# A change to a kernel

A Trainium2 kernel in raw Bass. Each change is traced through the code before it is run; then its result is given, and at the end why.

## The inputs

From the reference program:

~~~python
kernel_name = 'mk_recurrent_d1_jaxref_r8_281d79'
~~~

The reference program's inputs, by name, type and shape:

~~~text
L0_attn_x: float32 [16, 256, 128]
L0_attn_Wq: float32 [128, 128]
L0_attn_Aq: float32 [128, 8]
L0_attn_Bq: float32 [8, 128]
L0_attn_Wk: float32 [128, 128]
L0_attn_Ak: float32 [128, 8]
L0_attn_Bk: float32 [8, 128]
L0_attn_Wv: float32 [128, 128]
L0_attn_Av: float32 [128, 8]
L0_attn_Bv: float32 [8, 128]
L0_attn_Wp: float32 [128, 128]
L0_ffn_W1: float32 [8, 128, 512]
L0_ffn_b1: float32 [8, 512]
L0_ffn_W2: float32 [8, 512, 128]
L0_ffn_b2: float32 [8, 128]
L0_ffn_Wr: float32 [128, 8]
L0_ffn_br: float32 [8]
~~~

## The kernel

This version passes the check below. Parts that the changes do not touch are left out, as marked.

~~~python
from contextlib import ExitStack
import numpy as np
import concourse.bass as bass
import concourse.mybir as mybir
F32 = mybir.dt.float32
BF16 = mybir.dt.bfloat16
I32 = mybir.dt.int32
U32 = mybir.dt.uint32
ALU = mybir.AluOpType
ACT = mybir.ActivationFunctionType
AX = mybir.AxisListType
P = 128
NB, T, D = 16, 256, 128
NT = NB * T // P
H, DH = 16, 8
NP = H // 2
BLK = 64
NBLK = T // BLK
RANK = 8
LORA_SCALE = 16 / RANK
E, HID = 8, 512
VL = BLK
NC_H = HID // P
W2, NB1, CROW = HID, HID + NC_H * D, HID + NC_H * D + NC_H
WB = CROW + D
SLOT_TILES = (NB * T + E * (P - 1)) // P
# ... lines 27 to 38 stand in the diff
NX = len(XT)
XT_OF = {b: m for m, (b0, b1) in enumerate(XT) for b in range(b0, b1)}
NORM_VEC, NORM_ACT = (0, 1), (2, 4, 5)
NORM_POOL = tuple(n for n in range(NT) if n not in NORM_VEC + NORM_ACT)
UNITS = ([(3, (p, p + 1)) for p in range(0, NP, 2)] + [(2, (p, p + 1)) for p in range(0, NP, 2)]
         + [(1, tuple(range(p, p + 4))) for p in (0, 4)] + [(0, tuple(range(NP)))])
NU = len(UNITS)
# ... lines 46 to 52 left out
AHEAD = 4
TURN_O, PROJECT, TURN_MAX, TURN_BACK, VALUES_OF, OUT = 1, 1, 2, 3, 3, 4
# ... lines 55 to 57 left out
TILES_AT = {place: tuple(t for t, at in enumerate(PLACES) if at == place) for place in PLACES}
QUADS = (SLOT_TILES + 3) // 4
# ... lines 60 to 68 stand in the diff
CHUNK = 4
CHUNKS = NT // CHUNK
# ... lines 71 to 76 left out
def bank_uses():
# ... lines 78 to 92 left out
    for i in range(NB):
        for g, units in enumerate(GROUPS):
# ... lines 95 to 122 left out
            if (i, g) in TURN_AT:
                act.append(("rows", TURN_AT[i, g]))
# ... lines 125 to 128 left out
                    vec.append(("y", t - 1))
    vec.append(("o_tok", NB - 1))
# ... lines 131 to 142 stand in the diff
            return ctx.enter_context(nc.sbuf_tensor(name, shape, dt))
        def sem(name):
            return ctx.enter_context(nc.semaphore(name))
        banks = [ctx.enter_context(nc.psum_tensor(f"bank{i}", [P, 512], F32)) for i in range(8)]
        vec_bank, act_bank, pv_bank = banks[0:4], banks[4:7], banks[7]
# ... lines 148 to 156 left out
        ident_b = cb[:, 2 * BLK:2 * BLK + P]
        before_b = cb[:, 2 * BLK + P:2 * BLK + 2 * P]
        later_b = cb[:, 2 * BLK + 2 * P:2 * BLK + 2 * P + 2 * (NT + 1) * E].rearrange("p (h c) -> p h c", h=2)
        one_b = cb[:, 2 * BLK + 2 * P + 2 * (NT + 1) * E:2 * BLK + 2 * P + 2 * (NT + 1) * E + 1]
        dense = sb("dense", [P, 4 * P + E])
        w_raw = dense[:, 0:3 * P].rearrange("p (n d) -> p n d", n=3)
        wp_sb = dense[:, 3 * P:4 * P]
# ... lines 164 to 170 stand in the diff
        b1_sb = sb("b1_sb", [P, E, NC_H])
        b1_cols = sb("b1_cols", [P, E, NC_H, E])
        zeros = sb("zeros", [P, D])
        x_all = sb("x_all", [P, NT, D])
        xn_all = sb("xn_all", [P, NT, D])
        xnT_all = sb("xnT_all", [P, NB, T])
        s_all = xnT_all[:, :, :].rearrange("p b (j d) -> p (b j) d", d=D)
        stats = sb("stats", [P, NT, 6])
# ... lines 179 to 185 stand in the diff
        r32 = sb("r32", [P, 4, NT])
        r8 = sb("r8", [P, 8, E])
        r8i = sb("r8i", [P, 2, E], I32)
        slot_of = sb("slot_of", [P, NT], U32)
# ... lines 190 to 204 stand in the diff
        o2T = sb("o2T", [P, 2 * P])
        w_all = sb("w_all", [P, E, WB])
        w_slots = sb("w_slots", [P, 3, WB])
# ... lines 208 to 214 stand in the diff
        y_tok = xn_all
# ... lines 216 to 222 stand in the diff
            w_done xs_in0 xs_in1 y_out0 y_out1 y_out2
            gathered0 gathered1 gathered2 gathered3 gathered4 gathered5 gathered6 gathered7 tanh_done gate_done gated_done
            added added_vec last_done stored""".split()
        S = {n: sem(n) for n in names}
        vec_full, vec_empty = ([sem(f"vec_{n}{k}") for k in range(4)] for n in ("full", "empty"))
        act_full, act_empty = ([sem(f"act_{n}{k}") for k in range(3)] for n in ("full", "empty"))
        def wait(eng, name, value):
            if value > 0:
                eng.wait_ge(S[name], value)
# ... lines 232 to 234 left out
        def wait_vec_full(eng, *key):
            k, use = VEC[key]
            eng.wait_ge(vec_full[k], use + 1)
            return vec_bank[k], vec_empty[k]
        def wait_act_full(eng, *key):
            k, use = ACTS[key]
            eng.wait_ge(act_full[k], use + 1)
            return act_bank[k], act_empty[k]
        def wait_vec_emptied(eng, *key):
            k, use = VEC[key]
            eng.wait_ge(vec_empty[k], use + 1)
# ... lines 246 to 251 stand in the diff
            def load_x(c, n0, n1):
                sp.dma_start(x_all[:, n0:n1, :], x_tiles[:, n0:n1, :]).then_inc(S[f"x_in{c}"], 16)
            load_x(0, 0, 4)
            sp.dma_start(cf[:, :], const_f32).then_inc(S["ident_in"], 16)
            load_x(1, 4, 8)
            sp.dma_start(cb[:, :], const_bf16).then_inc(S["masks_in"], 16)
# ... lines 258 to 287 stand in the diff
            def load_rows(q):
                tiles = min(4, SLOT_TILES - 4 * q)
                if q == 0:
                    sp.wait_ge(S["scattered"], 16 * NT)
                if q >= 2:
                    k, use = ACTS["rows", q - 2]
                    sp.wait_ge(act_full[k], use + 1)
                sp.dma_start(xs_slot[:, q % 2, 0:tiles, :],
                             xs_dram[4 * q * P:(4 * q + tiles) * P].rearrange("(j p) d -> p j d", p=P)).then_inc(S[f"xs_in{q % 2}"], 16)
            def store_y(t):
                wait_vec_emptied(sp, "y", t)
                sp.dma_start(y_dram[t * P:(t + 1) * P, :], y_slot[:, t % 3, :]).then_inc(S[f"y_out{t % 3}"], 16)
            def store_out(c):
                if c < POOL_ADDS:
                    sp.wait_ge(S["added"], c + 1)
                else:
                    sp.wait_ge(S["added_vec"], c + 1 - POOL_ADDS)
                tiles = slice(CHUNK * c, CHUNK * (c + 1))
                sp.dma_start(out_tiles[:, tiles, :], y_tok[:, tiles, :]).then_inc(S["stored"], 16)
# ... lines 307 to 319 stand in the diff
                    if (i, g) in ROWS_AT:
                        load_rows(ROWS_AT[i, g])
# ... lines 322 to 329 left out
            sp.wait_ge(S["added_vec"], CHUNKS - POOL_ADDS)
            sp.dma_start(out_tiles[:, NT - 4:NT - 2, :], y_tok[:, NT - 4:NT - 2, :]).then_inc(S["stored"], 16)
            sp.wait_ge(S["last_done"], 1)
            sp.dma_start(out_tiles[:, NT - 2:NT, :], y_tok[:, NT - 2:NT, :]).then_inc(S["stored"], 16)
            sp.wait_ge(S["stored"], (CHUNKS + 1) * 16)
        @block.gpsimd
        def _(pool):
# ... lines 337 to 342 stand in the diff
            for r in range(2):
# ... lines 344 to 353 stand in the diff
                for n in range(n0, n1):
                    pool.indirect_dma_start(xs_dram[:, :], bass.IndirectOffsetOnAxis(slot_of[:, n:n + 1], axis=0),
                                            xn_all[:, n, :], None).then_inc(S["scattered"], 16)
            def gather(c):
                for n in range(CHUNK * c, CHUNK * (c + 1)):
                    pool.indirect_dma_start(y_tok[:, n, :], None, y_dram[:, :],
                                            bass.IndirectOffsetOnAxis(slot_of[:, n:n + 1], axis=0)).then_inc(S[f"gathered{c}"], 16)
# ... lines 361 to 376 left out
            third_part(4)
            for n in range(20, NT):
# ... lines 379 to 385 stand in the diff
            scatter(0, 6)
            third_part(6)
# ... lines 388 to 398 left out
            for c in range(CHUNKS):
                gather(c)
                if POOL_LAG <= c < POOL_LAG + POOL_ADDS:
# ... lines 402 to 415 stand in the diff
                act.activation(ln[:, 4, g], ln[:, 3, g], ACT.Sqrt).then_inc(S["std_done"], 1)
            def normalise(n):
                act.wait_ge(S["nmr_done"], 1 if n < 4 else 2)
                act.activation(xn_all[:, n, :], x_all[:, n, :], ACT.Identity, bias=nmr[:, n:n + 1], scale=rstd[:, n:n + 1]).then_inc(S["xn_act"], 1)
            def keep_xT(m):
                b0, b1 = XT[m]
# ... lines 422 to 436 stand in the diff
                for a in range(2):
                    half = slice(HALF * a, HALF * (a + 1))
                    last = act.activation(v_halves[b % 2][half, :, a, 0:DH], bank[half, 0:T].rearrange("p (c d) -> p c d", d=DH), ACT.Copy)
                    if a == 0:
                        last.then_inc(S["v_half_done"], 1)
# ... lines 442 to 473 stand in the diff
                if b > 0:
                    wait_act_full(act, "s", b - 1)
                act.activation(o2T[:, :], bank[:, 0:2 * P], ACT.Copy).then_inc(emptied, 1)
            def out_s(b):
                bank, emptied = wait_act_full(act, "s", b)
                act.activation(s_all[:, 2 * b:2 * b + 2, :], bank[:, 0:2 * D].rearrange("p (j d) -> p j d", d=D), ACT.Copy, scale=0.5).then_inc(emptied, 1)
            def gate_tanh(c):
                tiles = slice(CHUNK * c, CHUNK * (c + 1))
                act.wait_ge(S[f"gathered{c}"], 16 * CHUNK)
                wait(act, "gate_done", c - 1)
                act.activation(gate_e[c % 2], y_tok[:, tiles, :], ACT.Tanh, scale=0.5).then_inc(S["tanh_done"], 1)
            def turn_rows(q):
                bank, emptied = wait_act_full(act, "rows", q)
                tiles = min(4, SLOT_TILES - 4 * q)
                act.activation(xsT_slot[:, q % 2, 0:tiles, :].rearrange("p j k -> p (j k)"), bank[:, 0:tiles * P], ACT.Copy).then_inc(emptied, 1)
            def copy_weights(t):
# ... lines 490 to 492 left out
                act.activation(w_slot[t % 3], w_all[:, bass.ds(e, 1), :].rearrange("p o f -> p (o f)"), ACT.Copy).then_inc(S["w_done"], 1)
            def keep_o(b):
# ... lines 495 to 497 left out
                act.activation(oT[:, :], pv_bank[:, :], ACT.Copy).then_inc(S["oT_done"], 1)
            for i in range(NB):
                for g, units in enumerate(GROUPS):
                    for u in units:
                        n, pairs, ln_u = lens(u)
                        w, m = ln_u * len(pairs), i * NU + u
                        if m >= PROBS:
                            act.wait_ge(S["pv_ps"], (m - PROBS) // NU * NPV + BURST_OF[(m - PROBS) % NU] + 1)
                        bank, emptied = wait_act_full(act, "scores", i, u)
                        act.activation(probs[:, m % PROBS, 0:w], bank[:, 0:w], ACT.Exp).then_inc(emptied, 1)
# ... lines 508 to 543 left out
        def _(dve):
            seq = [0]
            def then(ins):
                seq[0] += 1
                ins.then_inc(S["dve_seq"], 1)
                dve.wait_ge(S["dve_seq"], seq[0])
            def moments(c, n0, n1):
# ... lines 551 to 557 stand in the diff
                dve.tensor_tensor(ln[:, 0, g], mean_e, mean_o, ALU.add)
                dve.tensor_tensor(ln[:, 1, g], mean_e, mean_o, ALU.subtract)
                then(dve.tensor_tensor(ln[:, 2, g], m2_e, m2_o, ALU.add))
                then(dve.tensor_tensor(ln[:, 1, g], ln[:, 1, g], ln[:, 1, g], ALU.mult))
                then(dve.tensor_scalar(ln[:, 2, g], ln[:, 2, g], 1.0 / D, EPS, ALU.mult, ALU.add))
                dve.scalar_tensor_tensor(ln[:, 3, g], ln[:, 1, g], 0.25, ln[:, 2, g], ALU.mult, ALU.add).then_inc(S["var_done"], 1)
# ... lines 564 to 569 left out
                dve.scalar_tensor_tensor(nmr[:, g], ln[:, 0, g], -0.5, rstd[:, g], ALU.mult, ALU.mult).then_inc(S["nmr_done"], 1)
# ... lines 571 to 573 left out
            def remainder(b):
                r = b % 2
# ... lines 576 to 583 stand in the diff
            dve.wait_ge(S["lora_ps"], 1)
            for n in range(3):
                dst = w_eff[:, n, :] if n < 2 else w_v[:, :, :]
                parts_of = (lambda a: a) if n < 2 else (lambda a: a.rearrange("p (a x) -> p a x", a=2))
                last = dve.scalar_tensor_tensor(dst, parts_of(pv_bank[:, n * P:(n + 1) * P]), LORA_SCALE, parts_of(w_raw[:, n, :]),
# ... lines 589 to 600 stand in the diff
                dve.tensor_reduce(row_max[b % 2][:, n, pairs[0]:pairs[-1] + 1],
                                  bank[:, 0:ln_u * len(pairs)].rearrange("p (c k) -> p c k", k=ln_u), AX.X, ALU.max).then_inc(emptied, 1)
            def max_parts(b, n):
                r = b % 2
                if n == 0:
                    for u in range(NU):
# ... lines 607 to 612 stand in the diff
                    dve.scalar_tensor_tensor(nmax_rem[:, :, :], row_max[r][:, :, :], -1.0, nmax[r][:, :, 0, :],
                                             ALU.mult, ALU.subtract).then_inc(S["nmax_r"], 1)
                if n == 2:
                    dve.wait_ge(S["nmax_r"], b + 1)
                    dve.tensor_copy(nmax[r][:, :, 1, :], nmax_rem[:, :, :]).then_inc(S["nmax2"], 1)
                if n == 3:
                    dve.wait_ge(S["nmax2"], b + 1)
                    dve.tensor_tensor(nmax[r][:, :, 2, :], nmax_rem[:, :, :], nmax[r][:, :, 1, :], ALU.subtract).then_inc(S["nmax3"], 1)
# ... lines 621 to 623 left out
            def keep_logits(m):
                b0, b1 = XT[m]
                tiles = slice(2 * b0, 2 * b1)
                bank, emptied = wait_vec_full(dve, "logits", m)
                if m == 0:
                    dve.wait_ge(S["biases_in"], 32)
                dve.tensor_tensor(logits[:, tiles, :], bank[:, 0:2 * (b1 - b0) * E].rearrange("p (n e) -> p n e", e=E),
                                  br_sb[:, :].unsqueeze(1).to_broadcast([P, 2 * (b1 - b0), E]), ALU.add).then_inc(emptied, 1)
            def choose():
# ... lines 633 to 638 left out
                dve.tensor_tensor(onehot_b[:, :, :], iota3, r32[:, 1, :].unsqueeze(2).to_broadcast(shape), ALU.is_equal).then_inc(S["onehot_done"], 1)
# ... lines 640 to 649 left out
            def token_slots():
                bank, emptied = wait_vec_full(dve, "rank")
                dve.tensor_tensor(m3[1], bank[:, 0:NT * E].rearrange("p (n e) -> p n e", e=E),
                                  r8[:, 4, :].unsqueeze(1).to_broadcast(shape), ALU.add).then_inc(emptied, 1)
# ... lines 654 to 664 left out
            def bias_columns():
                dve.wait_ge(S["biases_in"], 32)
                dve.tensor_scalar(w_all[:, :, NB1:CROW], b1_sb[:, :, :], -1.0, None, ALU.mult).then_inc(S["b1_done"], 1)
                then(dve.tensor_scalar(b1_cols[:, :, :, :], b1_sb[:, :, :].unsqueeze(3).to_broadcast([P, E, NC_H, E]), 0.0, None, ALU.max))
                flat = b1_cols[:, :, :, :].rearrange("p e c k -> p (e c k)")
# ... lines 670 to 681 stand in the diff
            for u in range(NU):
                unit_max(1, u)
            def divide(b, second):
                k, use = VEC["o_tok", b]
                ov = vec_bank[k][:, :].rearrange("p (c k) -> p c k", k=16)
                if not second:
                    dve.wait_ge(vec_full[k], use + 1)
                    dve.reciprocal(rz[:, :], ov[:, :, DH]).then_inc(S["rz_done"], 1)
                else:
# ... lines 691 to 693 left out
                    dve.tensor_tensor(o_tok[:, :, :].rearrange("p j (c d) -> p (j c) d", d=DH), ov[:, :, 0:DH],
                                      rz[:, :].unsqueeze(2).to_broadcast([P, 2 * H, DH]), ALU.mult).then_inc(vec_empty[k], 1)
            def relu(t):
# ... lines 697 to 699 left out
                dve.tensor_tensor(hT[:, t % 2], vec_bank[k][:, :].rearrange("p (c k) -> p c k", c=NC_H),
                                  w_slot[t % 3][:, NB1:CROW].unsqueeze(2).to_broadcast([P, NC_H, P]), ALU.max).then_inc(vec_empty[k], 1)
            def keep_y(t):
                bank, emptied = wait_vec_full(dve, "y", t)
                wait(dve, f"y_out{t % 3}", 16 * (t // 3))
                dve.tensor_tensor(y_slot[:, t % 3, :], bank[:, 0:D], w_slot[t % 3][:, CROW:WB], ALU.add).then_inc(emptied, 1)
            def crow_to_diag():
                bank, emptied = wait_vec_full(dve, "crow")
                dve.tensor_tensor(crow_diag, bank[0:E, 0:D].unsqueeze(1).to_broadcast([E, E, D]),
                                  ident_f[0:E, 0:E].unsqueeze(2).to_broadcast([E, E, D]), ALU.mult).then_inc(emptied, 1)
            def crow_keep(h):
                bank, emptied = wait_vec_full(dve, "crow", h)
                dve.tensor_copy(w_all[:, 4 * h:4 * h + 4, CROW:WB], bank[:, :].rearrange("p (e d) -> p e d", d=D)).then_inc(emptied, 1)
# ... lines 713 to 776 left out
        def _(pe):
# ... lines 778 to 787 left out
            pe.wait_ge(S["zero_src"], 1)
# ... lines 789 to 795 stand in the diff
                last = pe.matmul(pv_bank[:, n * P:(n + 1) * P], lora_b[:, n, :], lora_a[:, n, :], start=(n == 0), stop=True,
                                 skip_group_check=True)
# ... lines 798 to 802 left out
            def turn(m):
                b0, b1 = XT[m]
# ... lines 805 to 822 left out
            def route(m):
                b0, b1 = XT[m]
# ... lines 825 to 837 left out
            def rank():
                wait_act_emptied(pe, "counts")
                bank, full = begin_vec("rank")
                pe.matmul(bank[:, 0:NT * E], before_b, onehot_b[:, :, :].rearrange("p n e -> p (n e)"), start=True, stop=False,
                          skip_group_check=True)
                for h in range(2):
                    for c0, c1 in ((0, NT * E), (NT * E, (NT + 1) * E)):
# ... lines 845 to 855 stand in the diff
                for a in range(2):
                    rows, to = slice(HALF * a, HALF * (a + 1)), slice(HALF * (1 - a), HALF * (2 - a))
                    pe.matmul(bank[to, c * ln_u:(c + 1) * ln_u], q[rows, p, n * BLK:(n + 1) * BLK], k[rows, p, 0:(n + 1) * BLK],
                              start=(c == 0), stop=False, skip_group_check=True)
            def max_mask(u, bank, full):
                n, pairs, ln_u = lens(u)
                for a in range(2):
                    rows, to = slice(HALF * a, HALF * (a + 1)), slice(HALF * (1 - a), HALF * (2 - a))
                    last = pe.matmul(bank[to, 0:ln_u * len(pairs)].rearrange("p (c k) -> p c k", k=ln_u)[:, :, n * BLK:], ident_b[rows, rows],
                                     mask_qk[rows].unsqueeze(1).to_broadcast([HALF, len(pairs), BLK]), start=False, stop=True,
                                     skip_group_check=True)
                last.then_inc(full, 1)
            def scores_pair(b, u, c, bank):
# ... lines 869 to 871 left out
                for a in range(2):
                    rows = slice(HALF * a, HALF * (a + 1))
                    pe.matmul(bank[rows, c * ln_u:(c + 1) * ln_u], k[rows, p, kb * BLK:(kb + 1) * BLK], q[rows, p, kb * BLK:],
                              start=(c == 0), stop=False, skip_group_check=True)
            def scores_mask(u, bank, full):
                n, pairs, ln_u = lens(u)
                for a in range(2):
                    rows = slice(HALF * a, HALF * (a + 1))
                    last = pe.matmul(bank[rows, 0:ln_u * len(pairs)].rearrange("p (c k) -> p c k", k=ln_u)[:, :, 0:BLK], ident_b[rows, rows],
                                     mask_kq[rows].unsqueeze(1).to_broadcast([HALF, len(pairs), BLK]), start=False, stop=True,
                                     skip_group_check=True)
# ... lines 883 to 889 left out
                max_mask(u, bank, full)
# ... lines 891 to 897 stand in the diff
                if b + 2 < NB:
# ... lines 899 to 906 left out
            def values(b, burst):
                if burst == 0:
                    pe.wait_ge(S["v_half_done"], b + 1)
                    wait_act_emptied(pe, "v", b)
                    wait(pe, "oT_done", b)
                for w in BURSTS[burst]:
                    n, pairs, ln_u = lens(w)
                    kb = NBLK - 1 - n
                    wait_act_emptied(pe, "scores", b, w)
                    for c, p in enumerate(pairs):
                        j, half = p % 4, p // 4
                        last = pe.matmul(pv_bank[32 * j:32 * j + 32, half * T + kb * BLK:(half + 1) * T], v_diag[b % 2][:, kb, p, :],
                                         probs[:, (b * NU + w) % PROBS, c * ln_u:(c + 1) * ln_u], start=(kb == 0 and half == 0), stop=(kb == NBLK - 1),
                                         skip_group_check=True)
                last.then_inc(S["pv_ps"], 1)
# ... lines 922 to 931 stand in the diff
                bank, full = begin_vec("o_tok", b)
                for j in range(2):
                    for g in range(2):
                        last = pe.transpose(bank[:, (j * 2 + g) * P:(j * 2 + g + 1) * P], oT[:, g * T + j * P:g * T + (j + 1) * P], ident_f)
# ... lines 936 to 955 left out
            def hidden(t):
                pe.wait_ge(S["w_done"], t + 1)
                wait_act_emptied(pe, "rows", t // 4)
# ... lines 959 to 970 left out
            def constant_rows():
                pe.wait_ge(S["experts_in"], 16 * E)
                pe.wait_ge(S["b1_cols_done"], NC_H)
                bank, full = begin_vec("crow")
                for e in range(E):
                    for c in range(NC_H):
                        pe.matmul(bank[0:E, 0:D], b1_cols[:, e, c, :], w_all[:, e, W2 + c * D:W2 + (c + 1) * D], start=(e == 0 and c == 0), stop=False)
                pe.matmul(bank[0:E, 0:D], ones_f[0:E, 0:E], b2_sb, start=False, stop=True).then_inc(full, 1)
            def spread_rows(h):
                wait_vec_emptied(pe, "crow")
# ... lines 981 to 986 stand in the diff
            pe.wait_ge(S["w_eff_done"], 1)
# ... lines 988 to 990 left out
            project_v(0)
# ... lines 992 to 998 stand in the diff
                if u in (3, 5, 7):
                    route((u - 3) // 2)
            for u in range(NU):
# ... lines 1002 to 1048 left out
def shape_constants():
    def bf16_bits(a):
        u = np.asarray(a, np.float32).view(np.uint32)
        return ((u + 0x7fff + ((u >> 16) & 1)) >> 16).astype(np.uint16)
    def value(bits):
        return (bits.astype(np.uint32) << 16).view(np.float32)
    f = np.zeros((P, 2 * P + 64), np.float32)
    f[:, 0:P] = np.eye(P)
    f[:, P:2 * P] = 1.0
    f[:, 2 * P:2 * P + E] = np.arange(E) - E
    f[:, 2 * P + 8:2 * P + 8 + SLOT_TILES] = np.arange(SLOT_TILES)
    f[0:BLK, 2 * P + 50] = 1
    f[BLK:, 2 * P + 51] = 1
    i, j = np.arange(P)[:, None] % BLK, np.arange(BLK)[None, :]
    n, m = np.arange(P)[:, None], np.arange(P)[None, :]
    rows, columns = np.arange(NT * E)[:, None], np.arange((NT + 1) * E)[None, :]
    later = (rows % E == columns % E) & (rows // E < columns // E)
    later = later.reshape(2, P, (NT + 1) * E).transpose(1, 0, 2).reshape(P, 2 * (NT + 1) * E)
    b = np.concatenate([np.where(j > i, NEG, 0), np.where(j < i, NEG, 0), n == m, n < m, later, np.ones((P, 2))], axis=1)
    start = 2.0 ** (-2.0 ** (-(np.log2(H) - 3)))
    slope = np.array([start * start ** h for h in range(H)], np.float32).astype(np.float64)
    rise = slope.reshape(NP, 2).T[:, :, None] * np.arange(T)
    rise = rise.reshape(2, NP * T)
    cut, rest = [], rise
    for _ in range(3):
        cut.append(value(bf16_bits(rest)))
        rest = rest - cut[-1].astype(np.float64)
    q, k = np.zeros((2, 2, DH, NP * T)), np.zeros((2, 2, DH, NP * T))
# ... lines 1077 to 1085 stand in the diff
    from concourse.bass_utils import run_bass_kernel_spmd
    def pair_order(w):
        w = np.asarray(w)
        return w.reshape(w.shape[0], NP, 2, DH).transpose(0, 2, 3, 1).reshape(w.shape[0], H * DH)
    def halves(w):
        w = np.asarray(w)
# ... lines 1092 to 1098 stand in the diff
                                   np.asarray(L0_attn_Wp).T, np.asarray(L0_ffn_Wr)], axis=1),
# ... lines 1100 to 1107 stand in the diff
    args = [nc.dram_tensor(n, a.shape, mybir.dt.from_np(a.dtype), kind="ExternalInput").ap() for n, a in arrays.items()]
    out = nc.dram_tensor("out", (NB, T, D), F32, kind="ExternalOutput").ap()
    program(nc, *args, out)
    r = run_bass_kernel_spmd(nc, [arrays], core_ids=[0])
    return r.results[0]["out"]
~~~

## The check

Each version is built for the chip and then run in the instruction-level simulator with its race detector on. The run must end, and the outputs must be finite and agree with the reference within bounds. A version can fail by a data race, a semaphore race, a deadlock, NaN or inf, wrong values, a read of memory that it has not written, or a refusal by the build. The simulator fills memory that was never written with NaN and refuses most reads of bytes that still belong to an earlier tile.

## Change 1, to the kernel above

~~~diff
--- before.py
+++ after.py
@@ -27,12 +27,15 @@
 EPS = 1e-5
 LN_GROUPS = (slice(0, 4), slice(4, 8), slice(8, NT))
 NEG = -1e30
-PLACES_Q = ((0, 1, 2), (3, 5), (4,))
-PLACES_K = ((2, 3, 4), (0, 5), (1,))
-COPIES = [len(q) + len(k) for q, k in zip(PLACES_Q, PLACES_K)]
+PLACES_BOTH = ((2,), (5,), ())
+PLACES_Q = ((0, 1), (3,), (4,))
+PLACES_K = ((3, 4), (0,), (1,))
+COPIES = [len(both) + len(q) + len(k) for both, q, k in zip(PLACES_BOTH, PLACES_Q, PLACES_K)]
+PART_BUFS = 4
 ROW_STEP = 8
 CONST_SLOT, MAX_SLOT = 6, 7
-FIRST_MAX = 5 * ROW_STEP + MAX_SLOT
+FIRST_MAX, MAX_STEP = ROW_STEP + MAX_SLOT, 2 * ROW_STEP
+MAX_PARTS = 4
 HALF = 64
 STACKS = 4
 XT = ((0, 1), (1, 2)) + tuple((b, b + 2) for b in range(2, NB, 2))
@@ -60,9 +63,12 @@
 ROWS_PLACE = divmod(FIRST_TILE - 1, NG)
 TURN_AT = {PLACES[max(4 * q - 2, 0)]: q for q in range(1, QUADS)} | {ROWS_PLACE: 0}
 ROWS_AT = {PLACES[4 * q - 6]: q for q in range(2, QUADS)}
-EXPERTS_AT = {(2, 1): 0, (2, 4): 4}
-CROW_AT = (4, 1)
-CROW_SPREAD_AT = (4, 2)
+ZERO_CHUNKS = 5
+CLEAR_AT = {(0, 0): 0, (0, 1): 1, (0, 2): 2, (0, 4): 3, (0, 5): 4}
+EXPERT_AT = {(1 + e // 2, 4 + e % 2): e for e in range(E)}
+K_ON_ACT = 2
+CROW_AT = (5, 1)
+CROW_SPREAD_AT = (5, 2)
 XT_AT = {divmod(m, NG): m + 3 for m in range(NX - 3)}
 LOGITS_AT = {divmod(m + 1, NG): m + 3 for m in range(NX - 3)}
 CHOOSE_AT, COUNT_AT, RANK_AT = (1, 1), (1, 2), (1, 3)
@@ -131,12 +137,12 @@
     act += [("o2T", NB - 1), ("s", NB - 1)]
     return {key: (n % 4, n // 4) for n, key in enumerate(vec)}, {key: (n % 3, n // 3) for n, key in enumerate(act)}
 VEC, ACTS = bank_uses()
-def program(nc, x, w_dense, lora, br, b1, w_experts, const_f32, const_bf16, q_const_rows, k_const_rows, zero_rows, out):
+def program(nc, x, w_dense, lora, br, b1, w_experts, const_f32, const_bf16, const_rows, zero_rows, out):
     x_tiles = x.rearrange("b (j p) d -> p (b j) d", p=P)
     out_tiles = out.rearrange("b (j p) d -> p (b j) d", p=P)
     xs_dram = nc.dram_tensor("sorted_rows", [4 * QUADS * P, D], F32).ap()
     y_dram = nc.dram_tensor("expert_rows", [SLOT_TILES * P, D], F32).ap()
-    const_bf16, q_const_rows, k_const_rows, zero_rows = (a.bitcast(BF16) for a in (const_bf16, q_const_rows, k_const_rows, zero_rows))
+    const_bf16, const_rows, zero_rows = (a.bitcast(BF16) for a in (const_bf16, const_rows, zero_rows))
     ctx = ExitStack()
     with ctx:
         def sb(name, shape, dt=F32):
@@ -164,7 +170,8 @@
         wr_sb = dense[:, 4 * P:4 * P + E]
         w_eff = sb("w_eff", [P, 2, P])
         w_v = sb("w_v", [P, 2, BLK])
-        lora_sb = sb("lora_sb", [RANK, 7 * P])
+        hT = sb("hT", [P, 2, NC_H, P])
+        lora_sb = hT[0:RANK, :, :, :].rearrange("p r c k -> p (r c k)")[:, 0:7 * P]
         lora_a, lora_b = (lora_sb[:, 3 * n * P:3 * (n + 1) * P].rearrange("p (n d) -> p n d", n=3) for n in range(2))
         b2_sb = lora_sb[:, 6 * P:7 * P]
         br_sb = sb("br_sb", [P, E])
@@ -179,7 +186,7 @@
         ln = sb("ln", [P, 8, NT])
         rstd, nmr = sb("rstd", [P, NT]), sb("nmr", [P, NT])
         rem = sb("rem", [P, 2, 2, T])
-        parts = sb("parts", [P, 2, 3, 2, T], BF16)
+        parts = sb("parts", [P, PART_BUFS, 3, 2, T], BF16)
         logits = sb("logits", [P, NT, E])
         onehot_b = sb("onehot_b", [P, NT, E], BF16)
         tile_counts = sb("tile_counts", [P, 2, P], BF16)
@@ -190,15 +197,16 @@
         te_cmp = sb("te_cmp", [1, SLOT_TILES, E])
         te_f = sb("te_f", [1, 2, SLOT_TILES])
         tile_expert = sb("tile_expert", [1, SLOT_TILES], I32)
-        q_all, k_all = sb("q_stack", [P, STACKS, NP, T], BF16), sb("k_stack", [P, STACKS, NP, T], BF16)
+        qk_all = sb("qk_stack", [P, STACKS, NP, 2, T], BF16)
+        q_all, k_all = qk_all[:, :, :, 0], qk_all[:, :, :, 1]
         q_stack, k_stack = ([a[:, s] for s in range(STACKS)] for a in (q_all, k_all))
         v_diag = [sb(f"v_diag{r}", [P, NBLK, NP, 32]) for r in range(2)]
         v_halves = [v[:, :, :, :].rearrange("p n h (c d) -> p (n h) c d", c=2) for v in v_diag]
         probs = sb("probs", [P, PROBS, 512])
         row_max = [sb(f"row_max{r}", [P, NBLK, NP]) for r in range(2)]
-        nmax = [sb(f"nmax{r}", [P, NBLK, 3, NP], BF16) for r in range(2)]
+        nmax = [sb(f"nmax{r}", [P, NBLK, MAX_PARTS, NP], BF16) for r in range(2)]
         nmax_rem = sb("nmax_rem", [P, NBLK, NP])
-        nmaxT = [sb(f"nmaxT{r}", [3 * NP, 2 * T], BF16) for r in range(2)]
+        nmaxT = [sb(f"nmaxT{r}", [2 * MAX_PARTS * NP, T], BF16) for r in range(2)]
         oT = sb("oT", [P, 512])
         rz = sb("rz", [P, 2 * H])
         o_tok = sb("o_tok", [P, 2, D])
@@ -208,7 +216,6 @@
         w_slot = [w_slots[:, r] for r in range(3)]
         xs_slot = sb("xs_slot", [P, 2, 4, D])
         xsT_slot = sb("xsT_slot", [P, 2, 4, P])
-        hT = sb("hT", [P, 2, NC_H, P])
         crow_diag = hT[0:E, :, :, :].rearrange("p r c k -> p (r c k)").rearrange("p (e d) -> p e d", e=E)
         rt = xs_slot[:, :, :, :].rearrange("p r j d -> p (r j d)")[:, 0:3 * NT * E].rearrange("p (c n) -> p c n", c=3)
         y_slot = sb("y_slot", [P, 3, D])
@@ -216,7 +223,7 @@
         gate_e = [w_slot[r][:, 0:CHUNK * D].rearrange("p (j d) -> p j d", d=D) for r in range(2)]
         names = """x_in0 x_in1 x_in2 x_in3 x_in4 dense_in ident_in masks_in biases_in zero_src zero_rows_src zeros_out lora_ps w_eff_done experts_in
             var_done std_done nmr_done dve_seq xn_vec xn_pool xn_act lg_done part1_done part2_done part3_done
-            q1_out0 q1_out1 q2_out0 q2_out1 q3_out0 q3_out1 max_zeroed0 max_zeroed1
+            q1_out0 q1_out1 q1_out2 q1_out3 q2_out0 q2_out1 q2_out2 q2_out3 q3_out0 q3_out1 q3_out2 q3_out3 nmax_zero max_zeroed0 max_zeroed1
             const_rows_in vd_zero vd_one onehot_done counts_done slots_done tile_expert_done scattered
             max_in0 max_in1 nmax1 nmax_r nmax2 nmax3
             v_half_done pv_ps oT_done rz_done b1_done b1_cols_done crow_diag_done
@@ -246,6 +253,14 @@
         def wait_act_emptied(eng, *key):
             k, use = ACTS[key]
             eng.wait_ge(act_empty[k], use + 1)
+        def store_q(eng, b, part):
+            eng.wait_ge(S[f"part{part + 1}_done"], b + 1)
+            for c in PLACES_Q[part]:
+                eng.dma_start(q_all[c::ROW_STEP, b % STACKS], parts[:, b % PART_BUFS, part, 0]).then_inc(S[f"q{part + 1}_out{b % PART_BUFS}"], 16)
+        def store_k(eng, b, part):
+            eng.wait_ge(S[f"part{part + 1}_done"], b + 1)
+            for c in PLACES_K[part]:
+                eng.dma_start(k_all[c::ROW_STEP, b % STACKS], parts[:, b % PART_BUFS, part, 1]).then_inc(S[f"q{part + 1}_out{b % PART_BUFS}"], 16)
         block = ctx.enter_context(nc.Block())
         @block.sync
         def _(sp):
@@ -258,30 +273,27 @@
             load_x(2, 8, 16)
             load_x(3, 16, 24)
             load_x(4, 24, 32)
-            def store_part(b, part):
-                r = b % 2
+            def clear_max_rows(b):
+                wait_act_emptied(sp, "scores", b - STACKS, NU - 1)
+                sp.dma_start(q_all[FIRST_MAX::MAX_STEP, b % STACKS], zero_rows.rearrange("x (p t) -> x p t", p=NP)).then_inc(S[f"max_zeroed{b % 2}"], 16)
+            def store_both(b, part):
                 sp.wait_ge(S[f"part{part + 1}_done"], b + 1)
-                for s, (stack, places) in enumerate(((q_all, PLACES_Q), (k_all, PLACES_K))):
-                    for c in places[part]:
-                        sp.dma_start(stack[c::ROW_STEP, b % STACKS], parts[:, r, part, s]).then_inc(S[f"q{part + 1}_out{r}"], 16)
-            def store_parts(b):
-                if b >= STACKS:
-                    wait_act_emptied(sp, "scores", b - STACKS, NU - 1)
-                    sp.dma_start(q_all[MAX_SLOT::ROW_STEP, b % STACKS].rearrange("x p t -> x (p t)"),
-                                 zero_rows).then_inc(S[f"max_zeroed{b % 2}"], 16)
+                for c in PLACES_BOTH[part]:
+                    sp.dma_start(qk_all[c::ROW_STEP, b % STACKS].rearrange("x p s t -> x p (s t)"),
+                                 parts[:, b % PART_BUFS, part].rearrange("p s t -> p (s t)")).then_inc(S[f"q{part + 1}_out{b % PART_BUFS}"], 16)
+            def load_max_rows(b):
+                wait_act_emptied(sp, "nmax", b)
+                sp.dma_start(q_all[FIRST_MAX::MAX_STEP, b % STACKS], nmaxT[b % 2][:, :]).then_inc(S[f"max_in{b % 2}"], 16)
+            def clear_rows(c):
+                if c == 0:
+                    sp.wait_ge(S["zero_rows_src"], 1)
+                sp.dma_start(xs_dram.rearrange("(p n r) d -> p n (r d)", p=P, n=ZERO_CHUNKS)[:, c], w_all[:, 0, 0:HID * 2]).then_inc(S["zeros_out"], 16)
+            for b in range(AHEAD):
                 for part in range(3):
-                    store_part(b, part)
-            def load_max_rows(b):
-                r = b % 2
-                wait_act_emptied(sp, "nmax", b)
-                for a in range(2):
-                    rows = slice(HALF * a + FIRST_MAX, HALF * (a + 1), ROW_STEP)
-                    sp.dma_start(q_all[rows, b % STACKS], nmaxT[r][:, (1 - a) * T:(2 - a) * T]).then_inc(S[f"max_in{r}"], 16)
-            for b in range(AHEAD):
-                store_parts(b)
-            sp.wait_ge(S["zero_rows_src"], 1)
-            sp.dma_start(xs_dram.rearrange("(p r) d -> p (r d)", p=P).rearrange("p (n f) -> p n f", n=QUADS // 2),
-                         w_all[:, 0, 0:HID * 2].unsqueeze(1).to_broadcast([P, QUADS // 2, HID * 2])).then_inc(S["zeros_out"], 16)
+                    store_both(b, part)
+                    store_q(sp, b, part)
+                    if b >= K_ON_ACT:
+                        store_k(sp, b, part)
             load_max_rows(0)
             def load_expert(e):
                 sp.dma_start(w_all[:, e, 0:NB1], w_experts[e]).then_inc(S["experts_in"], 16)
@@ -307,13 +319,24 @@
             for i in range(NB):
                 for g in range(NG):
                     if i > 0 and g == 0 and i + 3 < NB:
-                        store_parts(i + 3)
-                    if (i, g) in EXPERTS_AT:
-                        sp.wait_ge(S["zeros_out"], 16)
-                        for e in range(4):
-                            load_expert(EXPERTS_AT[i, g] + e)
-                    if g == TURN_MAX + 1 and i + 1 < NB:
-                        load_max_rows(i + 1)
+                        if i + 3 >= STACKS:
+                            clear_max_rows(i + 3)
+                        for part in range(2):
+                            store_both(i + 3, part)
+                            store_q(sp, i + 3, part)
+                            store_k(sp, i + 3, part)
+                    if g == TURN_MAX + 1:
+                        if i + 1 < NB:
+                            load_max_rows(i + 1)
+                        if i > 0 and i + 3 < NB:
+                            store_q(sp, i + 3, 2)
+                            store_k(sp, i + 3, 2)
+                    if (i, g) in CLEAR_AT:
+                        clear_rows(CLEAR_AT[i, g])
+                    if (i, g) in EXPERT_AT:
+                        if EXPERT_AT[i, g] == 0:
+                            sp.wait_ge(S["zeros_out"], 16 * ZERO_CHUNKS)
+                        load_expert(EXPERT_AT[i, g])
                     if (i, g) == ROWS_PLACE:
                         load_rows(0)
                         load_rows(1)
@@ -337,6 +360,8 @@
             pool.memset(zeros[:, :], 0.0).then_inc(S["zero_src"], 1)
             for r in range(2):
                 pool.memset(v_diag[r][:, :, :, :], 0.0).then_inc(S["vd_zero"], 1)
+            for r in range(2):
+                pool.memset(nmax[r][:, :, :, :], 0.0).then_inc(S["nmax_zero"], 1)
             pool.memset(w_all[:, 0, 0:HID * 2], 0.0).then_inc(S["zero_rows_src"], 1)
             pool.wait_ge(S["vd_zero"], 2)
             pool.wait_ge(S["ident_in"], 16)
@@ -344,10 +369,10 @@
                 pool.tensor_copy(v_halves[r][:, :, :, DH], of_half.unsqueeze(1).to_broadcast([P, NBLK * NP, 2])).then_inc(S["vd_one"], 1)
             pool.wait_ge(S["vd_one"], 2)
             def third_part(b):
-                r = b % 2
-                wait(pool, f"q3_out{r}", 16 * COPIES[2] * (b // 2))
+                r = b % PART_BUFS
+                wait(pool, f"q3_out{r}", 16 * COPIES[2] * (b // PART_BUFS))
                 pool.wait_ge(S["part2_done"], b + 1)
-                pool.tensor_tensor(parts[:, r, 2], rem[:, r], parts[:, r, 1], ALU.subtract).then_inc(S["part3_done"], 1)
+                pool.tensor_tensor(parts[:, r, 2], rem[:, b % 2], parts[:, r, 1], ALU.subtract).then_inc(S["part3_done"], 1)
             def normalise(n):
                 pool.tensor_scalar(xn_all[:, n, :], x_all[:, n, :], rstd[:, n:n + 1], nmr[:, n:n + 1], ALU.mult, ALU.add).then_inc(S["xn_pool"], 1)
             def scatter(n0, n1):
@@ -379,7 +404,7 @@
                 normalise(n)
             third_part(5)
             pool.wait_ge(S["slots_done"], 1)
-            pool.wait_ge(S["zeros_out"], 16)
+            pool.wait_ge(S["zeros_out"], 16 * ZERO_CHUNKS)
             pool.wait_ge(S["xn_vec"], len(NORM_VEC))
             pool.wait_ge(S["xn_pool"], len(NORM_POOL))
             pool.wait_ge(S["xn_act"], len(NORM_ACT))
@@ -402,14 +427,14 @@
                     add_x(c - POOL_LAG)
         @block.scalar
         def _(act):
-            act.dma_start(lora_sb[:, :], lora).then_inc(S["dense_in"], 16)
+            act.dma_start(lora_sb, lora).then_inc(S["dense_in"], 16)
             act.dma_start(dense[:, :], w_dense).then_inc(S["dense_in"], 16)
-            for stack, src in ((q_all, q_const_rows), (k_all, k_const_rows)):
-                for j in range(2):
-                    act.dma_start(stack[CONST_SLOT + j::ROW_STEP].rearrange("x s p t -> x s (p t)"),
-                                  src[j].unsqueeze(1).to_broadcast([P // ROW_STEP, STACKS, NP * T])).then_inc(S["const_rows_in"], 16)
-            act.dma_start(br_sb[:, :], br.partition_broadcast(P)).then_inc(S["biases_in"], 16)
-            act.dma_start(b1_sb[:, :, :], b1).then_inc(S["biases_in"], 16)
+            act.wait_ge(S["zero_src"], 1)
+            act.activation(ln[:, 7, 0:1], zeros[:, 0:1], ACT.Sqrt)
+            def load_const_rows(j):
+                act.dma_start(qk_all[CONST_SLOT + j::ROW_STEP].rearrange("x b p s t -> x b (p s t)"),
+                              const_rows[j].unsqueeze(1).to_broadcast([P // ROW_STEP, STACKS, 2 * NP * T])).then_inc(S["const_rows_in"], 16)
+            load_const_rows(0)
             def deviation(group):
                 g = LN_GROUPS[group]
                 act.wait_ge(S["var_done"], group + 1)
@@ -422,15 +447,15 @@
                 bank, emptied = wait_act_full(act, "xT", m)
                 act.activation(xnT_all[:, b0:b1, :].rearrange("p b t -> p (b t)"), bank[:, 0:(b1 - b0) * T], ACT.Copy).then_inc(emptied, 1)
             def first_part(b):
-                r = b % 2
+                r = b % PART_BUFS
                 bank, _ = wait_vec_full(act, "qk", b)
-                wait(act, f"q1_out{r}", 16 * COPIES[0] * (b // 2))
+                wait(act, f"q1_out{r}", 16 * COPIES[0] * (b // PART_BUFS))
                 act.activation(parts[:, r, 0], bank[:, :].rearrange("p (s t) -> p s t", s=2), ACT.Copy).then_inc(S["part1_done"], 1)
             def second_part(b):
-                r = b % 2
+                r = b % PART_BUFS
                 wait_vec_emptied(act, "qk", b)
-                wait(act, f"q2_out{r}", 16 * COPIES[1] * (b // 2))
-                act.activation(parts[:, r, 1], rem[:, r], ACT.Copy).then_inc(S["part2_done"], 1)
+                wait(act, f"q2_out{r}", 16 * COPIES[1] * (b // PART_BUFS))
+                act.activation(parts[:, r, 1], rem[:, b % 2], ACT.Copy).then_inc(S["part2_done"], 1)
             def keep_v(b):
                 wait(act, "pv_ps", (b - 1) * NPV)
                 bank, emptied = wait_act_full(act, "v", b)
@@ -442,32 +467,41 @@
                 last.then_inc(emptied, 1)
             def max_rows(b):
                 r = b % 2
-                wait(act, f"max_in{r}", 32 * (b // 2))
+                wait(act, f"max_in{r}", 16 * (b // 2))
                 bank, emptied = wait_act_full(act, "nmax", b)
-                act.activation(nmaxT[r][:, :], bank[0:3 * NP, :], ACT.Copy).then_inc(emptied, 1)
+                act.activation(nmaxT[r][:, :], bank[0:2 * MAX_PARTS * NP, 0:T], ACT.Copy).then_inc(emptied, 1)
             def counts():
                 bank, emptied = wait_act_full(act, "counts")
                 act.activation(tile_counts[:, :, :], bank[:, 0:2].unsqueeze(2).to_broadcast([P, 2, P]), ACT.Copy).then_inc(emptied, 1)
             deviation(0)
+            load_const_rows(1)
             normalise(2)
             keep_xT(0)
             deviation(1)
             first_part(0)
             keep_xT(1)
             second_part(0)
+            store_k(act, 0, 0)
             first_part(1)
+            store_k(act, 0, 1)
+            second_part(1)
             normalise(4)
             normalise(5)
-            second_part(1)
+            store_k(act, 0, 2)
+            keep_xT(2)
+            store_k(act, 1, 0)
+            first_part(2)
+            store_k(act, 1, 1)
+            second_part(2)
+            store_k(act, 1, 2)
+            first_part(3)
+            second_part(3)
             act.wait_ge(S["vd_one"], 2)
             keep_v(0)
-            keep_xT(2)
-            first_part(2)
-            second_part(2)
-            first_part(3)
-            second_part(3)
+            act.dma_start(br_sb[:, :], br.partition_broadcast(P)).then_inc(S["biases_in"], 16)
+            act.dma_start(b1_sb[:, :, :], b1).then_inc(S["biases_in"], 16)
+            deviation(2)
             max_rows(0)
-            deviation(2)
             act.activation(ln[:, 7, 0:1], ln[:, 4, 0:1], ACT.Exp, scale=-1.0)
             def out_o2T(b):
                 bank, emptied = wait_act_full(act, "o2T", b)
@@ -551,7 +585,7 @@
                 dve.wait_ge(S[f"x_in{c}"], 16)
                 for n in range(n0, n1):
                     last = dve.bn_stats(stats[:, n, :], x_all[:, n, :])
-                then(last)
+                return last
             def statistics(group):
                 g = LN_GROUPS[group]
                 mean_e, m2_e, mean_o, m2_o = (stats[:, g, c] for c in (1, 2, 4, 5))
@@ -576,8 +610,8 @@
                 bank, emptied = wait_vec_full(dve, "qk", b)
                 dve.wait_ge(S["part1_done"], b + 1)
                 wait(dve, "part3_done", b - 1)
-                dve.tensor_tensor(rem[:, r], bank[:, :].rearrange("p (s t) -> p s t", s=2), parts[:, r, 0], ALU.subtract).then_inc(emptied, 1)
-            moments(0, 0, 4)
+                dve.tensor_tensor(rem[:, r], bank[:, :].rearrange("p (s t) -> p s t", s=2), parts[:, b % PART_BUFS, 0], ALU.subtract).then_inc(emptied, 1)
+            then(moments(0, 0, 4))
             statistics(0)
             for n in NORM_VEC:
                 normalise(n)
@@ -589,12 +623,12 @@
                                                 ALU.mult, ALU.add)
             then(last)
             dve.tensor_scalar(w_eff[:, 0, :], w_eff[:, 0, :], float(DH) ** -0.5, None, ALU.mult).then_inc(S["w_eff_done"], 1)
-            moments(1, 4, 8)
+            then(moments(1, 4, 8))
             statistics(1)
             remainder(0)
             remainder(1)
-            for c in range(2, 5):
-                moments(c, 8 * c - 8, 8 * c)
+            moments(2, 8, 16)
+            moments(3, 16, NT - NU)
             def unit_max(b, u):
                 n, pairs, ln_u = lens(u)
                 bank, emptied = wait_vec_full(dve, "max", b, u)
@@ -607,6 +641,7 @@
                         wait_vec_emptied(dve, "max", b, u)
                     if b >= 2:
                         wait_act_full(dve, "nmax", b - 2)
+                    dve.wait_ge(S["nmax_zero"], 2)
                     dve.tensor_scalar(nmax[r][:, :, 0, :], row_max[r][:, :, :], -1.0, None, ALU.mult).then_inc(S["nmax1"], 1)
                 if n == 1:
                     dve.wait_ge(S["nmax1"], b + 1)
@@ -670,12 +705,16 @@
                 for c in range(NC_H):
                     dve.tensor_copy(flat[:, c * E::NC_H * E + 1][:, 0:E], b1_sb[:, :, c]).then_inc(S["b1_cols_done"], 1)
             for u in range(NU):
+                if u == 0:
+                    remainder(2)
+                if u == 2:
+                    remainder(3)
                 unit_max(0, u)
-                if u == 1:
-                    remainder(2)
-                    remainder(3)
+                n = NT - NU + u
+                last = moments(1 + n // 8, n, n + 1)
                 if u in (3, 5, 7):
                     keep_logits((u - 3) // 2)
+            then(last)
             for n in range(4):
                 max_parts(0, n)
             statistics(2)
@@ -789,7 +828,7 @@
             cold = zeros[:, :].bitcast(BF16)
             def warm(count):
                 for n in range(count):
-                    pe.matmul(pv_bank[:, :], cold[:, 0:P], cold.unsqueeze(1).to_broadcast([P, 2, 2 * D]), start=True, stop=True)
+                    pe.matmul(vec_bank[3][:, :], cold[:, 0:P], cold.unsqueeze(1).to_broadcast([P, 2, 2 * D]), start=True, stop=True)
             warm(8)
             pe.wait_ge(S["dense_in"], 32)
             for n in range(3):
@@ -845,11 +884,10 @@
                         last = pe.matmul(bank[:, c0:c1], tile_counts[:, h, :], later_b[:, h, c0:c1], start=False, stop=(h == 1), skip_group_check=True)
                 last.then_inc(full, 1)
             def stack_ready(b):
-                r = b % 2
                 for part in range(3):
-                    pe.wait_ge(S[f"q{part + 1}_out{r}"], 16 * COPIES[part] * (b // 2 + 1))
+                    pe.wait_ge(S[f"q{part + 1}_out{b % PART_BUFS}"], 16 * COPIES[part] * (b // PART_BUFS + 1))
                 if b >= STACKS:
-                    pe.wait_ge(S[f"max_zeroed{r}"], 16 * ((b - STACKS) // 2 + 1))
+                    pe.wait_ge(S[f"max_zeroed{b % 2}"], 16 * ((b - STACKS) // 2 + 1))
             def max_pair(b, u, c, bank):
                 n, pairs, ln_u = lens(u)
                 q, k, p = q_stack[b % STACKS], k_stack[b % STACKS], pairs[c]
@@ -891,7 +929,7 @@
             def scores(b, u):
                 if u == 0:
                     stack_ready(b)
-                    pe.wait_ge(S[f"max_in{b % 2}"], 32 * (b // 2 + 1))
+                    pe.wait_ge(S[f"max_in{b % 2}"], 16 * (b // 2 + 1))
                     if b + 2 < NB:
                         stack_ready(b + 2)
                 bank, full = begin_act("scores", b, u)
@@ -922,10 +960,10 @@
             def turn_max(b):
                 pe.wait_ge(S["nmax3"], b + 1)
                 bank, full = begin_act("nmax", b)
-                by_block = bank[0:3 * NP, :].rearrange("p (a n k) -> p n a k", a=2, n=NBLK)
                 for n in range(NBLK):
-                    last = pe.matmul(by_block[:, n], nmax[b % 2][:, n].rearrange("p c h -> p (c h)"),
-                                     ident_b.rearrange("p (a k) -> p a k", a=2), start=(n == 0), stop=True, skip_group_check=True)
+                    for a in range(2):
+                        last = pe.matmul(bank[MAX_PARTS * NP * a:MAX_PARTS * NP * (a + 1), n * BLK:(n + 1) * BLK], nmax[b % 2][:, n].rearrange("p c h -> p (c h)"),
+                                         ident_b[:, HALF * (1 - a):HALF * (2 - a)], start=(n == 0), stop=True, skip_group_check=True)
                 last.then_inc(full, 1)
             def turn_o(b):
                 pe.wait_ge(S["oT_done"], b + 1)
@@ -981,6 +1019,7 @@
                 bank, full = begin_vec("crow", h)
                 pe.matmul(bank[:, :], ones_f[0:E, :], crow_diag[:, 4 * h:4 * h + 4, :].rearrange("p e d -> p (e d)"),
                           start=True, stop=True).then_inc(full, 1)
+            warm(10)
             pe.wait_ge(S["lora_ps"], 1)
             pe.wait_ge(S["ident_in"], 16)
             turn(0)
@@ -992,7 +1031,7 @@
             turn(2)
             project(2)
             project(3)
-            pe.wait_ge(S["const_rows_in"], 16 * 4)
+            pe.wait_ge(S["const_rows_in"], 16 * 2)
             pe.wait_ge(S["masks_in"], 16)
             for u in range(NU):
                 max_scores(0, u)
@@ -1077,9 +1116,9 @@
     for c in range(3):
         q[0, :, c], k[0, :, c] = 1, -cut[c]
         q[0, :, 3 + c], k[0, :, 3 + c] = cut[c], 1
-        k[1, :, 5 + c] = 1
-    q, k = (a.reshape(2, 2 * DH, NP * T) for a in (q, k))
-    return f, bf16_bits(b), bf16_bits(q), bf16_bits(k)
+        k[1, :, 1 + 2 * c] = 1
+    rows = np.stack([a.reshape(2, 2 * DH, NP, T) for a in (q, k)], axis=3).reshape(2, 2 * DH, 2 * NP * T)
+    return f, bf16_bits(b), bf16_bits(rows)
 def kernel(L0_attn_x, L0_attn_Wq, L0_attn_Aq, L0_attn_Bq, L0_attn_Wk, L0_attn_Ak, L0_attn_Bk, L0_attn_Wv, L0_attn_Av,
            L0_attn_Bv, L0_attn_Wp, L0_ffn_W1, L0_ffn_b1, L0_ffn_W2, L0_ffn_b2, L0_ffn_Wr, L0_ffn_br):
     import concourse.bacc as bacc
@@ -1092,7 +1131,7 @@
         return w.reshape(w.shape[0], NP, 2, DH).transpose(0, 2, 1, 3).reshape(w.shape[0], H * DH)
     w1, w2, b1 = (np.asarray(a) for a in (L0_ffn_W1, L0_ffn_W2, L0_ffn_b1))
     w_experts = np.concatenate([w1, w2.reshape(E, NC_H, P, D).transpose(0, 2, 1, 3).reshape(E, P, NC_H * D)], axis=2)
-    const_f32, const_bf16, q_rows, k_rows = shape_constants()
+    const_f32, const_bf16, const_rows = shape_constants()
     arrays = {
         "x": L0_attn_x,
         "w_dense": np.concatenate([pair_order(np.asarray(L0_attn_Wq).T), pair_order(np.asarray(L0_attn_Wk).T), halves(np.asarray(L0_attn_Wv).T),
@@ -1100,8 +1139,8 @@
         "lora": np.concatenate([pair_order(np.asarray(L0_attn_Aq).T), pair_order(np.asarray(L0_attn_Ak).T), halves(np.asarray(L0_attn_Av).T),
                                 *(np.asarray(a) for a in (L0_attn_Bq, L0_attn_Bk, L0_attn_Bv, L0_ffn_b2))], axis=1),
         "br": L0_ffn_br, "b1": b1.reshape(E, NC_H, P).transpose(2, 0, 1), "w_experts": w_experts,
-        "const_f32": const_f32, "const_bf16": const_bf16, "q_const_rows": q_rows, "k_const_rows": k_rows,
-        "zero_rows": np.zeros((2 * DH, NP * T), np.uint16),
+        "const_f32": const_f32, "const_bf16": const_bf16, "const_rows": const_rows,
+        "zero_rows": np.zeros((2 * MAX_PARTS, NP * T), np.uint16),
     }
     arrays = {n: np.ascontiguousarray(a) for n, a in arrays.items()}
     nc = bacc.Bacc("TRN2", target_bir_lowering=False, num_devices=1)
~~~

### Trace

1. Inventory.
- Constants: PLACES_BOTH splits off places shared by Q and K. PART_BUFS=4, FIRST_MAX=15, MAX_STEP=16, MAX_PARTS=4.
- Schedule: five zero chunks, one expert load per place, CROW_AT and CROW_SPREAD_AT one batch later.
- Buffers: one constant-rows input, lora_sb inside hT, four parts buffers, q/k interleaved in qk_all, nmax with 4 parts, nmaxT [64, T].
- Semaphores: q*_out0..3 and nmax_zero.
- SP: stores split, clear_max_rows, clear_rows, single load_max_rows. ACT: store_k for batches 0 and 1, early Sqrt, prologue reordered, biases later. Pool: nmax memsets.
- DVE: moments spread among unit_max, remainder(2)/(3) moved. PE: warm on vec_bank[3], warm(10), turn_max by halves. Host: k ones at 1+2c.

2. Are the split products the same? Part 0 held q (0,1,2), k (2,3,4); now both 2, q 0,1, k 3,4. Part 1 is both 5, q 3, k 0. Part 2 is q 4, k 1. COPIES becomes 5, 3, 2. For b=0, SP gives q1_out0 one plus two DMAs and ACT store_k gives two: 80 = 16*5. For b=2, SP issues all five. Part 2 gives 32. Counts agree.

3. Shapes: `qk_all[c::ROW_STEP, b % STACKS]` is [16, 8, 2, 256], regrouped to [16, 8, 512] = 65536 elements. The source `parts[:, r, part]` is [128, 512], also 65536, with partition 8x+pair landing at row c+8x, pair. The single stores take [128,256] into [16,8,256]. Order of elements agrees, and the q view merely has a pair stride of 512.

4. Reuse of parts. first_part(4) writes buffer 0 after `wait q1_out0 >= 80*1`; second_part(4) after 48; third_part(4) after 32. DVE's read of parts[0,0] in remainder(0) precedes, since ACT's second_part(0) waits for qk 0 emptied. Pool's read of parts[0,1] precedes second_part(4), because qk 4 emptied implies remainder(4), which waited part3_done >= 3. Batch 4 increments q1_out0 only after that 80 was reached, so PE's stack_ready(0) cannot be met by foreign increments. Last, b=15: buffer 3, wait 16*5*4=320; four batches (3,7,11,15) give 320.

5. Could the stores of a stack slot overtake PE reads? For i=1, b=4: clear_max_rows(4) waits scores(0, NU-1) emptied, then the stores follow on SP. Part 2 stores come at g=3 on the same sequencer, so they inherit that wait. i=12 gives b=15, the last. ACT stores only batches 0 and 1, first uses of slots. Ordered.

6. Max rows. q rows 15,31,...,127 are d=1,3,5,7 of each half in slot 7; k ones stand at d=1,3,5. d=7 has k=0 and a q from nmax part 3. Who writes that part? `pool.memset(nmax[r]...)` does, and DVE waits nmax_zero 2 before its first nmax write; PE waits nmax3. So part 3 is zero and visible. clear_max_rows writes 8 rows of [8,256] from zero_rows [8,2048], reshaped correctly.

7. turn_max: lhsT nmax[:, n] is [128,32], rhs ident_b 64 columns, output partitions 32a..32a+31, columns 64n..64n+63. `start=(n == 0)` is issued once for each quadrant; the PSUM page of the Trainium skill says clearing is by bank and 32-partition quadrant, so a=1's start leaves a=0's bits alone, and later n write fresh columns. Half a takes identity columns of half 1-a, as the old load did with (1-a)*T. nmaxT row a*32+c*8+pair goes to x=4a+c, pair. The counts of 16 per batch match: max_rows waits 16*(b//2), PE 16*(b//2+1).

8. Constant rows: stacking (2,16,NP,T) at axis 3 gives p s t order, which is qk_all's. Two DMAs, PE waits 32. load_max_rows(0) rewrites rows of slot 7 only after nmax 0, hence after PE's wait.

9. lora_sb in hT: 896 of 1024 columns on partitions 0..7. Readers are PE's LoRA matmuls and the b2 matmul that ends constant_rows. crow_to_diag writes the same bytes after wait_vec_full "crow", incremented by that very b2 matmul. relu(0) must come after (5,1) and (5,2); FIRST_TILE and PLACES are in left-out lines, as is copy_weights' wait. hT already held crow_diag, but the move by one batch cannot be closed from print.

10. warm on vec_bank[3]: operands [P,128] and [P,2,256], 512 columns. No engine reads vec_bank[3] before its first counted use, and PE writes are in issue order. warm(10) overlaps DVE's pv_bank read, but now in another bank.

11. Zeroing: xs_dram has 5120 rows, 40 per partition, 5 chunks of 8 rows = 1024 elements, equal to w_all[:, 0, 0:1024]. Pool waits 80. Expert 0 waits 80; other experts do not touch those bytes. Expert 7 goes at (4,5), before CROW at (5,1).

12. Is there a cycle in the prologue? ACT: store_k(0,2) needs third_part(0), which needs only second_part(0). first_part(2) needs project(2) after turn(2), which needs normalise 4,5, earlier on ACT. second_part(2) needs remainder(2), now ahead of unit_max(0,0). second_part(3) needs remainder(3) at u=2, after unit_max(0,0) and (0,1); those need stack_ready(0), whose K stores ACT has already issued. keep_logits(0) at u=3 waits biases_in 32, issued after second_part(3) and keep_v(0); remainder(3) is at u=2, so no ring. deviation(2) needs var_done 3 from statistics(2), after max_parts(0), which asks nothing of max_rows(0). Pool's part of the prologue is left out, but part3_done 2 was already needed before remainder(3), ahead of statistics(2).

13. Moments: tiles 8-15, 16-20, then 21..31 for u=0..10; `1 + n // 8` gives 3 for 21-23 and 4 for 24-31, the right load. `then(last)` waits the last bn_stats before statistics(2). The early Sqrt reads zeros after zero_src 1 and writes unused ln row 7.

14. In the main loop SP's part 2 stores wait later than before (after load_max_rows(i+1)). PE needs batch i+2 at scores(i), stored in iteration i-1.

15. Space: parts +6144, lora -3584, nmaxT -1024, nmax +128: net +1664 bytes. Visible buffers add to about 192520 without probs; probs is PROBS*2048 and PROBS is left out. Against about 212992 usable, nine fit and ten would miss by a few bytes. It stays open.

16. Weighing: no printed line yields a fault. Remaining risks are the build's space and the unseen first tile place relative to (5,2). The riskiest new access is the b2 matmul's read from hT against crow_diag's write, closed by `wait_vec_full(dve, "crow")`. The forecast is that the version passes.

Verdict before the run: it passes the check (chance of passing: 83 in 100).

### Result

The version passed the check. It also gave the right result on a Trainium2 chip.

## Why change 1 passed

A near version read memory that it had not written, or went out of bounds:

~~~text
RuntimeError: Attempt to read data for sbuf tensor ln (id: 20) accessed memory that's uninitialized
~~~

From that version to this one:

~~~diff
--- before.py
+++ after.py
@@ -430,5 +430,6 @@
             act.dma_start(lora_sb, lora).then_inc(S["dense_in"], 16)
             act.dma_start(dense[:, :], w_dense).then_inc(S["dense_in"], 16)
-            act.activation(ln[:, 7, 0:1], ln[:, 7, 1:2], ACT.Sqrt, scale=0.0)
+            act.wait_ge(S["zero_src"], 1)
+            act.activation(ln[:, 7, 0:1], zeros[:, 0:1], ACT.Sqrt)
             def load_const_rows(j):
                 act.dma_start(qk_all[CONST_SLOT + j::ROW_STEP].rearrange("x b p s t -> x b (p s t)"),
@@ -610,5 +611,5 @@
                 dve.wait_ge(S["part1_done"], b + 1)
                 wait(dve, "part3_done", b - 1)
-                dve.tensor_tensor(rem[:, r], bank[:, :].rearrange("p (s t) -> p s t", s=2), parts[:, r, 0], ALU.subtract).then_inc(emptied, 1)
+                dve.tensor_tensor(rem[:, r], bank[:, :].rearrange("p (s t) -> p s t", s=2), parts[:, b % PART_BUFS, 0], ALU.subtract).then_inc(emptied, 1)
             then(moments(0, 0, 4))
             statistics(0)
~~~

The easiest place to break is the new warm-up of the Sqrt table at the start of the ACT stream. No wait there orders any write of `ln` before it, and `statistics(0)`, on another engine, writes only rows 0 to 3, 5 and 6, so an operand taken from row 7 of `ln` has no writer.

The near version read `ln[:, 7, 1:2]` with `scale=0.0`. Here the zero scale does not remove the read, and the message names `ln` as uninitialized. No printed line ever writes row 7, column 1, so that line is the match. The other line that differs, in `remainder`, reads `parts` and not `ln`, so it cannot give this message; its index `r = b % 2` would have taken batch 0's first part for batch 2, a separate fault of values.

This version reads `zeros[:, 0:1]`, which Pool fills with `pool.memset(zeros[:, :], 0.0).then_inc(S["zero_src"], 1)`, and `act.wait_ge(S["zero_src"], 1)` puts that memset before the read. The result goes to `ln[:, 7, 0:1]`, which no printed line reads; the later Exp warm-up writes the same cell on the same engine. Pool's memset of `zeros` is its first printed instruction and needs nothing from ACT, so the wait makes no ring.

The deciding rule, that a version can fail by a read of memory that it has not written, comes from the check's text and the message. The skill pages give ACTIVATE as `func(scale * in + bias)`: NaN times 0 stays NaN, so the scale would not have helped either.

The trace in hindsight. The forecast was right. Step 13 decided this spot: "The early Sqrt reads zeros after zero_src 1". It gave the source and the wait, though step 16 ranked the `hT` overlay as the riskier access.

Recounted: `COPIES` 5, 3, 2; `NU` 11 and tiles 21 to 31; 40 rows per partition in 5 chunks; net growth 1664 bytes; 192520 bytes without `probs`.

Step 9 (`relu(0)` against the constant rows) and step 15 (`PROBS`) rested on left-out lines. The build settles that the space suffices, and the simulator run that its race detector found nothing in the `hT` order. Step 12 also rested in part on Pool's unprinted prologue, as it says; the run ended, so no deadlock there.

To carry over. When a change adds a dummy activation to load a table early, check that its input bytes already have a writer and that a wait orders the read after it; a scale of zero does not excuse reading a float input never written.
